# A change to a kernel

A Trainium2 kernel in raw Bass. Each change is traced through the code before it is run; then its result is given, and at the end why.

## The inputs

From the reference program:

~~~python
kernel_name = 'mk_gnn_preln_d2_gnn_r8_1206c7'
~~~

The reference program's inputs, by name, type and shape:

~~~text
x: float32 [12500, 256]
src: int32 [200000]
dst: int32 [200000]
edge_attr_16: float32 [200000, 16]
edge_attr_4: float32 [200000, 4]
L0_gnn_W_up0: float32 [64, 64]
L0_gnn_W_up1: float32 [64, 64]
L0_gnn_M1: float32 [16, 64]
L0_gnn_M2: float32 [64, 64]
L0_gnn_M3: float32 [64, 64]
L0_gnn_M4: float32 [64, 256]
L0_gnn_W_lin0: float32 [64, 64]
L0_gnn_W_lin1: float32 [64, 64]
L0_gnn_Wsc0: float32 [64, 64]
L0_gnn_Wsc1: float32 [64, 64]
L0_gnn_Wc0: float32 [64, 5]
L0_gnn_Wc1: float32 [64, 4]
L0_gnn_WB0: float32 [64, 64]
L0_gnn_WB1: float32 [64, 64]
L0_gnn_gamma0: float32 [64]
L0_gnn_beta0: float32 [64]
L0_gnn_gamma1: float32 [64]
L1_gnn_W1: float32 [256, 256]
L1_gnn_al1: float32 [4, 64]
L1_gnn_ar1: float32 [4, 64]
L1_gnn_b1: float32 [256]
L1_gnn_W2: float32 [256, 256]
L1_gnn_al2: float32 [4, 64]
L1_gnn_ar2: float32 [4, 64]
L1_gnn_b2: float32 [256]
~~~

## The kernel

This version passes the check below. Parts that the changes do not touch are left out, as marked.

~~~python
from contextlib import ExitStack
import numpy as np
import concourse.bass as bass
from concourse import mybir
F32, I32, BF16 = mybir.dt.float32, mybir.dt.int32, mybir.dt.bfloat16
ALU, ACT = mybir.AluOpType, mybir.ActivationFunctionType
X = mybir.AxisListType.X
P = 128
N, E, C, H, HID, R = 12500, 200000, 64, 4, 64, 16
D = 4 * C
NT = -(-N // P)
NP_ = NT * P
# ... lines 13 to 15 left out
HALF = 4 * P
SBT = 32
SB = -(-E // (SBT * P))
T = SB * SBT
EP = T * P
TG = 14
TP = T // TG
CH = EP // P
GR = D + 2 * H
FR = D + H
SPARE = 4
# ... lines 27 to 30 left out
class Signal:
    def __init__(self, sem, per=1, inc=1, ahead=0):
        self.sem, self.per, self.inc, self.base = sem, per, inc, ahead * per * inc
    def at(self, i, k=None, back=0):
        k = (self.per if k is None else k) - back * self.per
        return i * (self.per * self.inc) + (self.base + k * self.inc)
class Count:
    def __init__(self, sem):
        self.sem, self.n = sem, 0
    def up(self, ins):
        ins.then_inc(self.sem, 1)
        self.n += 1
        return self.n
def bc(ap, dim, shape):
    return ap.unsqueeze(dim).to_broadcast(shape)
def col(ap, n):
    return bass.IndirectOffsetOnAxis(ap=ap[:, n:n + 1], axis=0)
# ... lines 48 to 53 left out
def program(nc, a, out):
    q = Shared()
    q.a, q.out, q.sems = a, out, []
    top = ExitStack()
    with top:
# ... lines 59 to 62 left out
        def sb(ctx, name, shape, dt=F32):
            return ctx.enter_context(nc.sbuf_tensor(unique(name), shape, dt))
        def pb(ctx, name, shape, dt=F32):
            return ctx.enter_context(nc.psum_tensor(unique(name), shape, dt))
        def sem(name):
            q.sems.append(nc.alloc_semaphore(name=unique(name)))
            return q.sems[-1]
        def dram(name, shape, dt=F32):
            return nc.dram_tensor(name, shape, dt, kind="Internal").ap()
        q.sb, q.pb, q.sem = sb, pb, sem
        q.table0 = dram("table0", (NP_, D))
        q.table1 = dram("table1", (NP_, FR))
        q.hT_d = dram("hT_d", (P, 2, NP_))
# ... lines 76 to 88 stand in the diff
        q.lastpos = sb(top, "lastpos", [P, T])
        q.whole = sb(top, "whole", [P, T])
        q.start_f = sb(top, "start_f", [P, SB, P], BF16)
        q.start_b = sb(top, "start_b", [P, SB, P], BF16)
# ... lines 93 to 98 left out
        q.cut_f = sb(top, "cut_f", [P, P])
        q.upto = sb(top, "upto", [P, P])
        q.row_idx = sb(top, "row_idx", [P, P], I32)
        q.first_idx = sb(top, "first_idx", [P, P], I32)
# ... lines 103 to 108 stand in the diff
        layer0_edges(nc, q)
        cleared(nc, q)
        stitch(nc, q, q.sums0, D, "s0")
        layer0_update(nc, q)
# ... lines 113 to 120 left out
def structure(nc, q):
    a, sb, pb = q.a, q.sb, q.pb
    line = a["dst_line"]
    with ExitStack() as c:
        ii = sb(c, "ii", [P, P], I32)
        d, dp, dn = (sb(c, n, [TP, TG, P], I32) for n in ("d", "dp", "dn"))
        same, pos, lp = (sb(c, n, [TP, TG, P]) for n in ("same", "pos", "lp"))
# ... lines 128 to 130 left out
        hi, lo = (sb(c, n, [TP, TG]) for n in ("hi", "lo"))
        oh = sb(c, "oh", [TP, 2, TG, P], BF16)
        cnt, cum, zero = (sb(c, n, [P, P]) for n in ("cnt", "cum", "zero"))
        m = [sb(c, f"m{k}", [P, SB, P], I32) for k in range(2)]
# ... lines 135 to 143 stand in the diff
        own = Count(q.sem("st_pool"))
        made = {}
        lay = [(src, dst, g0) for src, dst in ((lp, q.lastpos), (same, q.whole)) for g0 in range(0, TG, 4)]
        flat = lambda x: x[:, :, :].rearrange("p g e -> p (g e)")[:, ::-1]
        with nc.Block() as block:
            @block.gpsimd
            def _(eng):
                eng.iota(ii[:, :], pattern=[[1, P]], base=0, channel_multiplier=0).then_inc(s_io, 1)
                n = own.up(eng.memset(q.ident[:, :], 0.0))
                eng.wait_ge(own.sem, n)
# ... lines 154 to 156 left out
                eng.wait_ge(own.sem, n)
                eng.affine_select(out=q.upper[:, :], in_=q.upper[:, :], compare_op=ALU.is_gt, fill=0.0, base=0,
                                  pattern=[[1, P]], channel_multiplier=-1).then_inc(s_up, 1)
                eng.iota(fi_i[:, :], pattern=[[TP * P, TG]], base=0, channel_multiplier=P).then_inc(s_fi, 1)
                eng.iota(q.node_id[:, :], pattern=[[P, P]], base=0, channel_multiplier=1).then_inc(s_nid, 1)
                eng.wait_ge(s_nid, 1)
            @block.vector
            def _(eng):
# ... lines 165 to 186 left out
                    made["oh"] = dv.up(eng.tensor_tensor(oh[:, j, :, :], bc(v[:, :], 2, [TP, TG, P]),
                                                         bc(q.iota_f[:TP, :], 1, [TP, TG, P]), ALU.is_equal))
# ... lines 189 to 191 left out
                made["lp"] = n = dv.up(eng.tensor_tensor_scan(flat(lp), flat(same), flat(pos), 0.0, ALU.mult, ALU.add))
# ... lines 193 to 208 left out
                eng.wait_ge(dv.sem, f)
                eng.tensor_copy(q.fix_idx[:, :], fi[:, :])
                made["whole"] = dv.up(eng.tensor_copy(same[:, :, :], bc(wh[:, :], 2, [TP, TG, P])))
# ... lines 212 to 217 stand in the diff
                    eng.wait_ge(s_lp, x + 1)
                    made["lay"].append(dv.up(eng.tensor_copy(
                        dst[:, g0 * TP:g1 * TP].rearrange("p (g t) -> p g t", t=TP), ps[x % 2][:, 0:g1 - g0, 0:TP])))
                eng.wait_ge(s_c, 32)
                eng.tensor_tensor(q.samep[:, :], c0[:, :], c1[:, :], ALU.is_equal)
                eng.tensor_copy(q.chunk_node[:, :], c0[:, 0:1])
                for x, mask in enumerate((q.start_f, q.start_b)):
                    if x == 0:
                        eng.wait_ge(s_m0, 64)
                    eng.wait_ge(s_m1, 64 * (x + 1))
# ... lines 228 to 234 left out
            def _(eng):
                view = lambda o: line[o:o + EP].rearrange("(g p e) -> p g e", p=TP, e=P)
                for x, o in ((dp, 0), (d, 1), (dn, 2)):
                    eng.dma_start(x[:, :, :], view(o)).then_inc(s_d, 16)
                for x, o in ((c0, 1), (c1, 0)):
                    eng.dma_start(x[:, :], line[o:o + EP].rearrange("(p e) -> p e", p=P)).then_inc(s_c, 16)
                mview = lambda o: line[o:o + EP].rearrange("(s t e) -> t s e", t=SBT, e=P)
                for h in range(H):
                    eng.dma_start(m[0][h * SBT:(h + 1) * SBT, :, :], mview(1)).then_inc(s_m0, 16)
                for h in range(H):
                    eng.dma_start(m[1][h * SBT:(h + 1) * SBT, :, :], mview(0)).then_inc(s_m1, 16)
                eng.wait_ge(dv.sem, made["z"])
                eng.dma_start(q.er_start.rearrange("(p e) h -> p (e h)", p=P), z[:, :]).then_inc(s_z, 16)
# ... lines 248 to 253 stand in the diff
                eng.wait_ge(dv.sem, made["oh"])
                for g in range(TG):
                    ins = eng.matmul(hist[:, :], oh[:, 0, g, :], oh[:, 1, g, :], start=g == 0, stop=g == TG - 1)
                ins.then_inc(s_hist, 1)
                eng.wait_ge(s_up, 1)
                eng.wait_ge(dv.sem, made["cum"])
                eng.matmul(pre[:, :], q.upper[:, :], cum[:, P - 1:P], start=True, stop=True).then_inc(s_pre, 1)
                eng.wait_ge(s_id, 1)
                eng.wait_ge(dv.sem, made["cut"])
                eng.transpose(hist[:, :], cum[:, :], q.ident[:, :]).then_inc(s_cumT, 1)
                for x, (src, dst, g0) in enumerate(lay):
                    eng.wait_ge(dv.sem, max(made["lp"] if src is lp else made["whole"], made["lay"][x - 2] if x > 1 else 0))
# ... lines 266 to 268 left out
def layer0_nodes(nc, q):
    a, sb, pb = q.a, q.sb, q.pb
    B = 3
    with ExitStack() as c:
# ... lines 273 to 279 left out
        up = [sb(c, f"up{b}", [P, 2, D]) for b in range(B)]
        pT = [pb(c, f"pT{b}", [P, 2, 2 * P]) for b in range(2)]
        pU = [pb(c, f"pU{b}", [P, 2, D]) for b in range(2)]
        s_wz, s_w = q.sem("n0_wz"), q.sem("n0_w")
        s_x, s_tab, s_hts = ([q.sem(f"n0_{n}{b}") for b in range(B)] for n in ("x", "tab", "hts"))
        s_end = [q.sem(f"n0_end{b}") for b in range(2)]
        s_mv, s_rs, s_z, s_le, s_pT, s_h, s_pU, s_up = (q.sem("n0_" + n) for n in ("mv", "rs", "z", "le", "pT", "h", "pU", "up"))
        dv = Count(q.sem("n0_dv"))
        xin = a["x"].rearrange("(i k p) d -> i p k d", k=2, p=P)
        table = q.table0.rearrange("(i k p) d -> i p k d", k=2, p=P)
        with nc.Block() as block:
# ... lines 291 to 314 left out
            def _(eng):
                for i in range(NPAIR):
                    if i > 1:
                        eng.wait_ge(s_le, i - 1)
                    for k in range(2):
                        eng.indirect_dma_start(out=ends[i % 2][:, k, :], out_offset=None, in_=a["dst_rows"],
                                               in_offset=col(q.cut_idx, 2 * i + k)).then_inc(s_end[i % 2], 16)
# ... lines 322 to 398 left out
def node_edges(nc, q):
    sb, pb = q.sb, q.pb
# ... lines 401 to 405 left out
        dv = Count(q.sem("ne_dv"))
# ... lines 407 to 427 left out
            def _(eng):
                eng.wait_ge(s_cut, 1)
                eng.transpose(tr[:, 0, :], cut[:, :], q.ident[:, :]).then_inc(s_cutT, 1)
                eng.wait_ge(s_made, 1)
                for k, x in enumerate((cum, beg, non)):
                    eng.transpose(tr[:, k, :], x[:, :], q.ident[:, :]).then_inc(s_T, 1)
            @block.sync
            def _(eng):
                eng.wait_ge(s_cum, 1)
                eng.dma_start(line(1), cum[:, :]).then_inc(s_out, 16)
                eng.dma_start(q.behind_d[0:1], non[0, 0:1]).then_inc(s_out, 16)
                eng.wait_ge(s_out, 32)
                eng.dma_start(beg[:, :], line(0)).then_inc(s_in, 16)
# ... lines 441 to 675 stand in the diff
    base, skip = (sums, 0) if gat else (q.sums0_x, q.spare)
    CK = T // 4
    with ExitStack() as c:
# ... lines 679 to 690 left out
        s_fac, s_exp, s_al, s_ff, s_dm, s_sum = (q.sem(f"{name}_{n}") for n in ("fac", "exp", "al", "ff", "dm", "sum"))
        s_out, s_fin = (q.sem(f"{name}_{n}") for n in ("out", "fin"))
        dv = Count(q.sem(f"{name}_dv"))
        made = {"used": [], "dme": [], "fu": [], "ou": []}
# ... lines 695 to 699 left out
        with nc.Block() as block:
            @block.sync
            def _(eng):
                eng.dma_start(tl[:, :, :], sums.rearrange("(g p e) c -> p g e c", p=TP, e=P)[:, :, P - 1, :]).then_inc(s_tl, 16)
            @block.vector
            def _(eng):
                made["cb"] = dv.up(eng.memset(cb[:, :, 0:1], 0.0))
                if gat:
# ... lines 708 to 711 left out
                    for x, gs in enumerate([g for g in fours for _ in range(2)]):
                        eng.wait_ge(s_dm, x + 1)
                        dst = (mT, dT)[x % 2]
# ... lines 715 to 815 left out
                def _(eng):
                    for k, x in enumerate((al, gm)):
                        eng.wait_ge(s_fac, k + 1)
                        eng.activation(x[:, :], x[:, :], ACT.Exp).then_inc(s_exp, 1)
                    for k, x in enumerate((hd, cp)):
                        eng.wait_ge(s_al, k + 1)
                        eng.activation(x[:, :, D + H:GR], x[:, :, D + H:GR], ACT.Exp).then_inc(s_exp, 1)
# ... lines 823 to 834 left out
def layer0_update(nc, q):
    a, sb, pb = q.a, q.sb, q.pb
    RB = 3
# ... lines 838 to 855 left out
        s_wz, s_w, s_sw, s_stat = (q.sem("up_" + n) for n in ("wz", "w", "sw", "stat"))
        s_row, s_hs = ([q.sem(f"up_{n}{b}") for b in range(RB)] for n in ("row", "hs"))
        s_st = [q.sem(f"up_st{b}") for b in range(2)]
        s_m, s_pG, s_gT, s_pA, s_sq, s_B, s_pO, s_o, s_bn, s_rt = (q.sem("up_" + n) for n in ("m", "pG", "gT", "pA", "sq", "B", "pO", "o", "bn", "rt"))
        dv = Count(q.sem("up_dv"))
        half = lambda k: slice(k * C, (k + 1) * C)
# ... lines 862 to 877 left out
                def load(g):
                    w = width(g)
                    for k in range(2):
                        n0 = 4 * g * P + k * w
                        for h in range(2):
                            eng.dma_start(hs[g % RB][half(k), h::2, 0:w], q.hT_d[half(h), :, n0:n0 + w]).then_inc(s_hs[g % RB], 16)
# ... lines 884 to 898 left out
            def _(eng):
                for g in range(NQUAD):
                    if g >= RB:
                        eng.wait_ge(s_pG, g - RB + 1)
                    for x, t in enumerate(tiles_of(g)):
                        eng.indirect_dma_start(out=rows[g % RB][:, x, :], out_offset=None, in_=q.sums0_x, element_offset=q.spare,
                                               in_offset=col(q.row_idx, t)).then_inc(s_row[g % RB], 16)
# ... lines 906 to 1049 left out
    a, sb, pb = q.a, q.sb, q.pb
    B = 3
# ... lines 1052 to 1063 left out
        s_w, s_we = q.sem("n1_w"), q.sem("n1_we")
        s_in, s_x1 = ([q.sem(f"n1_{n}{b}") for b in range(B)] for n in ("in", "x1"))
        s_tab, s_sc = ([q.sem(f"n1_{n}{b}") for b in range(2)] for n in ("tab", "sc"))
        s_n, s_pN, s_mv, s_rs, s_z, s_pZ, s_h, s_pF, s_f = (q.sem("n1_" + n) for n in ("n", "pN", "mv", "rs", "z", "pZ", "h", "pF", "f"))
        dv = Count(q.sem("n1_dv"))
# ... lines 1069 to 1075 left out
                def load(g):
                    w = size(g) // 2 * P
                    eng.dma_start(oT[g % B][:, :, 0:w], q.oT_d[g, :, :, 0:w]).then_inc(s_in[g % B], 16)
                    eng.dma_start(x[g % B][:, 0:size(g), :], nodes(a["x"], g)).then_inc(s_in[g % B], 16)
# ... lines 1080 to 1103 left out
            def _(eng):
                for g in range(NQUAD):
                    eng.wait_ge(s_f, g + 1)
                    for i, t in enumerate(tiles_of(g)):
                        eng.indirect_dma_start(out=q.er_start, out_offset=col(q.first_idx, t), in_=f[g % 2][:, i, FR:GR],
                                               in_offset=None, bounds_check=EP - 1, oob_is_err=False).then_inc(s_sc[g % 2], 16)
                for b in range(2):
                    eng.wait_ge(s_sc[b], scattered(NQUAD - 1 - (NQUAD - 1 - b) % 2))
# ... lines 1112 to 1161 left out
                def features(g):
                    eng.wait_ge(s_h, g + 1)
                    if g > 0:
                        eng.wait_ge(s_f, g)
                    for i in range(size(g)):
                        for j in range(2):
                            ins = eng.matmul(pF[:, i, 0:GR], hT[g % 2][:, j, i * P:(i + 1) * P], we[:, j, :], start=j == 0, stop=j == 1)
                    ins.then_inc(s_pF, 1)
# ... lines 1170 to 1210 left out
    a, sb, pb = q.a, q.sb, q.pb
    B = 3
    with ExitStack() as c:
        bias = sb(c, "bias", [P, D])
# ... lines 1215 to 1221 left out
        dv = Count(q.sem(f"o{n}_dv"))
# ... lines 1223 to 1237 left out
            s_x1, s_out = ([q.sem(f"o{n}_{y}{b}") for b in range(B)] for y in ("x1", "out"))
# ... lines 1239 to 1371 left out
                    def features(g):
                        eng.wait_ge(s_h, g + 1)
                        if g > 0:
                            eng.wait_ge(s_f, g)
                        for i in range(size(g)):
                            for j in range(2):
                                ins = eng.matmul(pF[:, i, 0:GR], hT[g % 2][:, j, i * P:(i + 1) * P], we[:, j, :], start=j == 0, stop=j == 1)
                        ins.then_inc(s_pF, 1)
# ... lines 1380 to 1386 left out
    sb = q.sb
# ... lines 1388 to 1393 left out
            def _(eng):
                eng.indirect_dma_start(out=ini[:, :], out_offset=None, in_=q.er_d, in_offset=col(q.chunk_node, 0)).then_inc(s_ini, 16)
            @block.sync
            def _(eng):
                eng.dma_start(ch[:, :, :].rearrange("p e h -> p (e h)"), q.er_start.rearrange("(p e) h -> p (e h)", p=P)).then_inc(s_ch, 16)
                for h in range(H):
                    eng.wait_ge(s_held, h + 1)
                    eng.dma_start(q.er_edge.rearrange("h (p e) -> h p e", p=P)[h, :, :], held[:, h, :]).then_inc(s_out, 16)
                eng.wait_ge(s_out, 16 * H)
            @block.vector
            def _(eng):
                eng.wait_ge(s_ini, 16)
                eng.wait_ge(s_ch, 16)
                for h in range(H):
                    eng.tensor_tensor_scan(held[:, h, :], q.samep[:, :], ch[:, :, h], ini[:, h:h + 1], ALU.mult, ALU.add).then_inc(s_held, 1)
def gat_edges(nc, q, n):
    a, sb, pb = q.a, q.sb, q.pb
    NQ = SBT // 4
    with ExitStack() as c:
        er = sb(c, f"er_g{n}", [P, SB, P])
        ix = sb(c, f"ix_g{n}", [P, 2, SBT], I32)
        gb = sb(c, f"gb_g{n}", [P, 2, SBT, FR])
# ... lines 1416 to 1418 left out
        sel = sb(c, f"sel_g{n}", [P, 2, 4, P])
        ost = sb(c, f"ost_g{n}", [P, 2, 4, GR])
        pE = pb(c, f"pE{n}", [P, P])
        pW = pb(c, f"pW{n}", [P, 2, P])
        po = [pb(c, f"po{k}_{n}", [P, 2, 512]) for k in range(2)]
        nm = lambda x: f"{x}_g{n}"
        s_er = q.sem(nm("er"))
        s_ix = [Signal(q.sem(nm(f"ix{p}")), inc=16) for p in range(2)]
        s_g = [Signal(q.sem(nm(f"g{p}")), per=SBT, inc=16) for p in range(2)]
        s_elc = Signal(q.sem(nm("elc")))
        s_elT = Signal(q.sem(nm("elT")))
        s_d = Signal(q.sem(nm("d")))
        s_w = Signal(q.sem(nm("w")))
        s_wT = Signal(q.sem(nm("wT")))
        s_we = Signal(q.sem(nm("we")))
        s_msg = Signal(q.sem(nm("msg")), per=NQ)
        s_sum = Signal(q.sem(nm("sum")), per=2 * NQ, ahead=2)
        s_ev = Signal(q.sem(nm("ev")), per=2 * NQ, ahead=1)
        s_st = [Signal(q.sem(nm(f"st{p}")), per=NQ // 2, inc=16, ahead=1) for p in range(2)]
        dv = Signal(q.sem(nm("dv")), per=6)
        out_v = q.sums1.rearrange("(b j p) c -> b p j c", j=4, p=P)
        def over(eng, body, first=None):
            if first:
                first()
            with eng.Fori(0, SB // 2) as i:
                for p in range(2):
                    body(i * 2 + p, i, p, False)
            body(SB - 1, SB // 2, 0, True)
        assert SB % 2 == 1
        PREP = (NQ - 2, NQ - 1)
        with nc.Block() as block:
# ... lines 1450 to 1512 left out
            def _(eng):
# ... lines 1514 to 1527 left out
                def body(s, i, p, last):
# ... lines 1529 to 1540 left out
            def _(eng):
# ... lines 1542 to 1558 left out
                def body(s, i, p, last):
                    eng.wait_ge(s_we.sem, s_we.at(s))
                    for k in range(1, NQ + 1):
# ... lines 1562 to 1566 left out
                        eng.tensor_tensor(f, f, bc(gb[:, p, tl, D:FR], 3, [P, 4, H, C]), ALU.mult).then_inc(s_msg.sem, 1)
# ... lines 1568 to 1570 left out
def kernel(**inputs):
# ... lines 1572 to 1577 left out
    src, dst = _np.asarray(inputs["src"]), _np.asarray(inputs["dst"])
# ... lines 1579 to 1581 left out
    rbf = _np.concatenate([_np.asarray(inputs["edge_attr_16"]), _np.zeros((pad + SPARE * 1024, R), _np.float32)])
    sh = _np.concatenate([_np.asarray(inputs["edge_attr_4"]), _np.zeros((pad + SPARE * 1024, 4), _np.float32)])
    arrays = {
        "x": _np.concatenate([x, _np.zeros((NP_ - N, D), x.dtype)]),
# ... lines 1586 to 1592 stand in the diff
        if k[:2] in ("L0", "L1"):
            arrays[k] = _np.asarray(v)
    arrays["L1_gnn_W1"] = by_plane(arrays["L1_gnn_W1"].T).T
# ... lines 1596 to 1602 left out
~~~

## The check

Each version is built for the chip and then run in the instruction-level simulator with its race detector on. The run must end, and the outputs must be finite and agree with the reference within bounds. A version can fail by a data race, a semaphore race, a deadlock, NaN or inf, wrong values, a read of memory that it has not written, or a refusal by the build. The simulator fills memory that was never written with NaN and refuses most reads of bytes that still belong to an earlier tile. The race detector takes semaphore waits and drains, with what follows from them, as order. Queue order serves between TensorE's matmuls and transposes, except in the row-tile case below; on another engine it does not order a compute instruction's write after an earlier compute instruction's read, whatever the distance. It also counts as data races, when nothing orders them, two engines on one PSUM bank and 32-partition quadrant, reads included; two matmuls from different row tiles of one tiling mode into one bank and quadrant; and two Pool instructions in which different Q7 cores both read or both write the same 16 partitions, the cores being counted from each operand's start partition. A wait on an engine's compute instruction covers its earlier compute instructions. Most reads of SBUF or PSUM bytes last written under another tensor's name are refused, padding included.

## Change 1, to the kernel above

~~~diff
--- before.py
+++ after.py
@@ -76,13 +76,14 @@
         q.oT_d = dram("oT_d", (NQUAD, P, 4, 2 * P))
         q.x1_d = dram("x1_d", (NP_, D))
         q.er_d = dram("er_d", (NP_, H))
-        q.sums0_x = dram("sums0", (8 * P + EP, D))
-        q.sums0 = q.sums0_x[8 * P:, :]
-        q.spare = 8 * P * D
+        q.sums0_x = dram("sums0", (4 * P + EP, D))
+        q.sums0 = q.sums0_x[4 * P:, :]
+        q.spare = 4 * P * D
         q.sums1 = dram("sums1", (EP, GR))
         q.er_start = dram("er_start", (EP, H))
         q.behind_d = dram("behind", (1 + P * P,))
         q.er_edge = dram("er_edge", (H, EP))
+        q.pos_d = dram("pos_d", (5, EP + SPARE * 8 * P), BF16)
         q.iota_f = sb(top, "iota_f", [P, P])
         q.ident = sb(top, "ident", [P, P])
         q.upper = sb(top, "upper", [P, P])
@@ -103,6 +104,7 @@
         q.some = sb(top, "some", [P, P])
         q.eps_c = sb(top, "eps_c", [P, 1])
         q.stat = sb(top, "stat", [P, 4])
+        q.steps = sb(top, "steps", [5, P], BF16)
         structure(nc, q)
         layer0_nodes(nc, q)
         node_edges(nc, q)
@@ -135,9 +137,14 @@
         eq = sb(c, "eq", [P, SB, P], BF16)
         c0, c1 = (sb(c, n, [P, CH], I32) for n in ("c0", "c1"))
         z = sb(c, "z", [P, CH * H])
+        mp, one = (sb(c, n, [TP, TG, P], BF16) for n in ("mp", "one"))
+        prow = (oh[:, 0, :, :], oh[:, 1, :, :], mp[:, :, :], one[:, :, :], one[:, :, :])
+        n2, nl = (sb(c, n, [1, P], I32) for n in ("n2", "nl"))
+        nrow = sb(c, "nrow", [1, 5, P], BF16)
         ps = [pb(c, f"ps_s{k}", [P, 4, P]) for k in range(2)]
+        sq_i, sl_i = dn, dp
         hist, pre = pb(c, "hist", [P, P]), pb(c, "pre", [P, 1])
-        s_d, s_m0, s_m1, s_c, s_z = (q.sem("st_" + n) for n in ("d", "m0", "m1", "c", "z"))
+        s_d, s_m0, s_m1, s_c, s_z, s_pos = (q.sem("st_" + n) for n in ("d", "m0", "m1", "c", "z", "pos"))
         s_io, s_id, s_up, s_fi, s_nid = (q.sem("st_" + n) for n in ("io", "id", "up", "fi", "nid"))
         s_hist, s_pre, s_cumT, s_lp = (q.sem("st_" + n) for n in ("hist", "pre", "cumT", "lp"))
         dv = Count(q.sem("st_dv"))
@@ -212,6 +219,22 @@
                 eng.wait_ge(s_cumT, 1)
                 eng.tensor_copy(q.cut_f[:, :], hist[:, :])
                 eng.tensor_copy(q.cut_idx[:, :], hist[:, :])
+                k = dv.up(eng.tensor_tensor(sq_i[:, :, :], lp[:, :, :], lp[:, :, :], ALU.mult))
+                f = dv.up(eng.tensor_tensor(n2[:, :], q.iota_f[0:1, :], q.iota_f[0:1, :], ALU.mult))
+                eng.memset(prow[3], 1.0)
+                eng.memset(nrow[:, 0:2, :], 1.0)
+                eng.tensor_scalar(prow[2], lp[:, :, :], -2.0, None, ALU.mult)
+                eng.tensor_copy(nrow[:, 2, :], q.iota_f[0:1, :])
+                eng.wait_ge(dv.sem, k)
+                k = dv.up(eng.tensor_scalar(sl_i[:, :, :], sq_i[:, :, :], 127, None, ALU.bitwise_and))
+                eng.wait_ge(dv.sem, f)
+                f = dv.up(eng.tensor_scalar(nl[:, :], n2[:, :], 127, None, ALU.bitwise_and))
+                eng.wait_ge(dv.sem, k)
+                eng.tensor_copy(prow[1], sl_i[:, :, :])
+                made["prow"] = dv.up(eng.tensor_tensor(prow[0], sq_i[:, :, :], sl_i[:, :, :], ALU.subtract))
+                eng.wait_ge(dv.sem, f)
+                eng.tensor_copy(nrow[:, 4, :], nl[:, :])
+                made["nrow"] = dv.up(eng.tensor_tensor(nrow[:, 3, :], n2[:, :], nl[:, :], ALU.subtract))
                 made["lay"] = []
                 for x, (src, dst, g0) in enumerate(lay):
                     g1 = min(g0 + 4, TG)
@@ -248,6 +271,13 @@
                 eng.wait_ge(dv.sem, made["m1"])
                 for h in range(H):
                     eng.dma_start(m[1][h * SBT:(h + 1) * SBT, :, :], mview(2)).then_inc(s_m1, 16)
+                eng.wait_ge(dv.sem, made["prow"])
+                for r in range(5):
+                    eng.dma_start(q.pos_d[r, 0:EP].rearrange("(g p e) -> p g e", p=TP, e=P), prow[r]).then_inc(s_pos, 16)
+                    eng.dma_start(q.pos_d[r, EP:].rearrange("(p e) -> p e", e=P), one[0:SPARE * 8, 0, :]).then_inc(s_pos, 16)
+                eng.wait_ge(dv.sem, made["nrow"])
+                eng.dma_start(q.steps[:, :], nrow[0:1, :, :]).then_inc(s_pos, 16)
+                eng.wait_ge(s_pos, 176)
                 eng.wait_ge(s_z, 16)
             @block.tensor
             def _(eng):
@@ -441,235 +471,277 @@
 def layer0_edges(nc, q):
     a, sb, pb = q.a, q.sb, q.pb
     B = 4
+    K = 2 * B
     with ExitStack() as c:
-        m1 = sb(c, "m1", [2 * R, 2 * HID])
-        m23 = sb(c, "m23", [2 * HID, 2, 2 * HID])
+        m1 = sb(c, "m1", [4 * R, 2 * HID])
+        m23 = sb(c, "m23", [2 * HID, 2, HID])
         m4 = sb(c, "m4", [2 * HID, D])
-        at = sb(c, "at", [2 * R, B, HALF])
+        at = sb(c, "at", [4 * R, 2, HALF])
         sh = sb(c, "sh", [P, B, 8, 4])
         ix = sb(c, "ix", [P, B, 8], I32)
+        pos = sb(c, "pos", [5, 2, SBT // 2, P], BF16)
         gb = sb(c, "gb", [P, B, 8, 4, C])
-        r = sb(c, "r", [P, 2, HALF])
-        r3 = sb(c, "r3", [P, 2, HALF])
-        t02 = sb(c, "t02", [P, 2, 4, 2, C])
-        sel = sb(c, "sel", [P, 2, 4, P])
+        r = [sb(c, f"r{n}", [P, 2, HALF]) for n in range(2)]
+        r3 = sb(c, "r3", [P, 2, 2, HALF])
+        sel = sb(c, "sel", [P, 4, 4, P])
         msg = sb(c, "msg", [P, 2, 4, 4, C])
-        dots = sb(c, "dots", [P, 4, 4, 3, C])
-        tmp = sb(c, "tmp", [P, 4, 3, C])
+        tmp = sb(c, "tmp", [P, 2, 4, 4, C])
+        dots = sb(c, "dots", [P, 4, 3, C])
         qd = sb(c, "qd", [P, 4, C])
-        p1 = sb(c, "p1", [P, 4, C])
         ost = sb(c, "ost", [P, 2, 4, D])
-        pm = [pb(c, f"pm{k}", [P, HALF]) for k in range(2)]
+        pm = pb(c, "pm", [P, 2, HALF])
         pt = [pb(c, f"pt{k}", [P, 4, D]) for k in range(2)]
         po = pb(c, "po", [P, 4, D])
         s_wz, s_w, s_m4 = (q.sem("l0_" + n) for n in ("wz", "w", "m4"))
-        s_at = [Signal(q.sem(f"at{g}"), inc=16) for g in range(B)]
-        s_at[0].base = 16
+        s_at = [Signal(q.sem(f"at{m}"), inc=16, ahead=1 - m) for m in range(2)]
+        s_pos = [Signal(q.sem(f"pos{m}"), inc=16) for m in range(2)]
         s_sh = [Signal(q.sem(f"sh{g}"), inc=16) for g in range(B)]
         s_ix = [Signal(q.sem(f"ix{g}"), inc=16) for g in range(B)]
         s_g = [Signal(q.sem(f"g{g}"), per=8, inc=16) for g in range(B)]
-        s_dot = Signal(q.sem("dot"), per=2 * B)
-        s_mm = Signal(q.sem("mm"), per=3 * B)
-        s_si = Signal(q.sem("si"), per=3 * B)
+        s_mm = Signal(q.sem("mm"), per=6)
+        s_si = Signal(q.sem("si"), per=6)
         s_mm.base = s_si.base = 3
-        s_t = Signal(q.sem("t"), per=2 * B)
-        s_ts = Signal(q.sem("ts"), per=2 * B)
-        s_msg = Signal(q.sem("msg"), per=2 * B, ahead=1)
-        s_sum = Signal(q.sem("sum"), per=2 * B, ahead=1)
-        s_ev = Signal(q.sem("ev"), per=2 * B, ahead=1)
+        s_pt = Signal(q.sem("pt"), per=K)
+        s_ts = Signal(q.sem("ts"), per=K)
+        s_dd = Signal(q.sem("dd"), per=K)
+        s_sel = Signal(q.sem("sel"), per=K, ahead=1)
+        s_msg = Signal(q.sem("msg"), per=K, ahead=1)
+        s_sum = Signal(q.sem("sum"), per=K, ahead=1)
+        s_ev = Signal(q.sem("ev"), per=K, ahead=1)
         s_st = [Signal(q.sem(f"st{k}"), per=B, inc=16, ahead=1) for k in range(2)]
-        dv = Signal(q.sem("dv"), per=2 * B * 7)
-        s1_of = lambda g, ts: bc(sh[:, g, ts, 1:4], 3, [P, 4, 3, C])
+        dv = Signal(q.sem("dv"), per=K * 8, ahead=1)
         out_v = q.sums0_x.rearrange("(b j p) c -> b p j c", j=4, p=P)
+        pos_v = q.pos_d.rearrange("r (s t e) -> r s t e", t=SBT // 2, e=P)
+        hid = lambda h: slice(h * HID, (h + 1) * HID)
+        group = lambda k: ((k - 1) // 2) % B
+        pair = lambda k: ((k - 1) // 4) % 2
+        def over(eng, body):
+            with eng.Fori(0, SB - 1) as i:
+                body(i, False)
+            body(SB - 1, True)
         with nc.Block() as block:
             @block.sync
             def _(eng):
                 for s in s_st:
                     eng.sem_inc(s.sem, s.base)
-                def load(i, g):
+                def features(i, m):
+                    eng.dma_start(at[:, m, :], a["rbf"][i * 2 + m, :, :]).then_inc(s_at[m].sem, 16)
+                def positions(i, m):
+                    eng.dma_start(pos[:, m, :, :], pos_v[:, i * 2 + m, :, :]).then_inc(s_pos[m].sem, 16)
+                def edges(i, g):
                     eng.dma_start(ix[:, g, :], a["src_cols"][i * B + g, :, :]).then_inc(s_ix[g].sem, 16)
-                    eng.dma_start(at[:, g, :], a["rbf"][i * B + g, :, :]).then_inc(s_at[g].sem, 16)
                     eng.dma_start(sh[:, g, :, :].rearrange("p t k -> p (t k)"), a["sh"][i * B + g, :, :]).then_inc(s_sh[g].sem, 16)
-                def store(i, k):
-                    eng.wait_ge(s_ev.sem, s_ev.at(i, k))
-                    eng.nop(nofuse=True)
-                    eng.dma_start(out_v[i * (2 * B) + (k - 1), :, :, :], ost[:, k % 2, :, :]).then_inc(s_st[k % 2].sem, 16)
+                def body(i, last):
+                    for k in range(1, K + 1):
+                        eng.wait_ge(s_ev.sem, s_ev.at(i, k - 1))
+                        eng.nop(nofuse=True)
+                        eng.dma_start(out_v[i * K + (k - 1), :, :, :], ost[:, (k - 1) % 2, :, :]).then_inc(s_st[(k - 1) % 2].sem, 16)
+                        if k == 4:
+                            eng.wait_ge(s_mm.sem, s_mm.at(i, 1))
+                            eng.nop(nofuse=True)
+                            features(i + 1, 1)
+                        if k == 8 and not last:
+                            eng.wait_ge(s_mm.sem, s_mm.at(i, 4))
+                            eng.nop(nofuse=True)
+                            features(i + 2, 0)
+                        if k % 2 == 0 and not last:
+                            eng.wait_ge(s_msg.sem, s_msg.at(i, k))
+                            eng.nop(nofuse=True)
+                            edges(i + 1, group(k))
+                            if k in (4, 8):
+                                eng.wait_ge(s_sel.sem, s_sel.at(i, k))
+                                eng.nop(nofuse=True)
+                                positions(i + 1, pair(k))
                 for g in range(B):
-                    load(0, g)
+                    edges(0, g)
+                for m in range(2):
+                    features(0, m)
+                    positions(0, m)
                 eng.wait_ge(s_wz, 1)
                 for h in range(2):
-                    here = slice(h * HID, (h + 1) * HID)
-                    eng.dma_start(m1[h * R:(h + 1) * R, here], a["L0_gnn_M1"]).then_inc(s_w, 16)
-                    eng.dma_start(m4[here, :], a["L0_gnn_M4"]).then_inc(s_w, 16)
+                    for g in range(2):
+                        eng.dma_start(m1[(2 * g + h) * R:(2 * g + h + 1) * R, hid(h)], a["L0_gnn_M1"]).then_inc(s_w, 16)
+                    eng.dma_start(m4[hid(h), :], a["L0_gnn_M4"]).then_inc(s_w, 16)
                     for n in range(2):
-                        eng.dma_start(m23[here, n, here], a[f"L0_gnn_M{n + 2}"]).then_inc(s_w, 16)
-                with eng.Fori(0, SB) as i:
+                        eng.dma_start(m23[hid(h), n, :], a[f"L0_gnn_M{n + 2}"]).then_inc(s_w, 16)
+                eng.wait_ge(s_mm.sem, 1)
+                features(1, 0)
+                over(eng, body)
+                eng.wait_ge(s_ev.sem, s_ev.at(SB - 1, K))
+                eng.dma_start(out_v[SB * K, :, :, :], ost[:, K % 2, :, :]).then_inc(s_st[K % 2].sem, 16)
+                eng.wait_ge(s_st[0].sem, s_st[0].at(SB - 1) + 16)
+                eng.wait_ge(s_st[1].sem, s_st[1].at(SB - 1))
+                for m in range(2):
+                    eng.wait_ge(s_at[m].sem, 16 * (SB + 1))
+            @block.gpsimd
+            def _(eng):
+                def body(i, last):
                     for g in range(B):
-                        store(i, 2 * g + 1)
-                        store(i, 2 * g + 2)
-                        eng.wait_ge(s_msg.sem, s_msg.at(i, 2 * g + 2))
+                        eng.wait_ge(s_ix[g].sem, s_ix[g].at(i))
+                        eng.wait_ge(s_msg.sem, s_msg.at(i, 2 * g + 2, back=1))
                         eng.nop(nofuse=True)
-                        load(i + 1, g)
-                for k in (1, 2):
-                    store(SB - 1, 2 * B + k)
-                    eng.wait_ge(s_st[k % 2].sem, s_st[k % 2].at(SB - 1, B + 1))
-                for g in range(B):
-                    for s in (s_ix[g], s_sh[g]):
-                        eng.wait_ge(s.sem, s.at(SB))
-                    eng.wait_ge(s_at[g].sem, 16 * (SB + 1))
-            @block.gpsimd
-            def _(eng):
-                def gathers(i, g):
-                    eng.wait_ge(s_ix[g].sem, s_ix[g].at(i))
-                    eng.wait_ge(s_msg.sem, s_msg.at(i, 2 * g + 2, back=1))
-                    eng.nop(nofuse=True)
-                    for j in range(8):
-                        eng.indirect_dma_start(out=gb[:, g, j, :, :].rearrange("p a c -> p (a c)"), out_offset=None,
-                                               in_=q.table0[:, :],
-                                               in_offset=bass.IndirectOffsetOnAxis(ap=ix[:, g, j:j + 1], axis=0)).then_inc(s_g[g].sem, 16)
-                def products(i, g):
-                    eng.wait_ge(s_g[g].sem, s_g[g].at(i))
-                    eng.wait_ge(s_sh[g].sem, s_sh[g].at(i))
-                    for k in (2 * g + 1, 2 * g + 2):
-                        ts = slice(4 * ((k - 1) % 2), 4 * ((k - 1) % 2) + 4)
-                        eng.wait_ge(s_msg.sem, s_msg.at(i, k - 4))
-                        eng.nop(nofuse=True)
-                        eng.tensor_tensor(dots[:, k % 4, :, :, :], gb[:, g, ts, 1:4, :], s1_of(g, ts), ALU.mult).then_inc(s_dot.sem, 1)
-                with eng.Fori(0, SB) as i:
-                    gathers(i, 0)
-                    for g in range(1, B):
-                        gathers(i, g)
-                        products(i, g - 1)
-                    products(i, B - 1)
+                        for j in range(8):
+                            eng.indirect_dma_start(out=gb[:, g, j, :, :].rearrange("p a c -> p (a c)"), out_offset=None,
+                                                   in_=q.table0[:, :],
+                                                   in_offset=bass.IndirectOffsetOnAxis(ap=ix[:, g, j:j + 1], axis=0)).then_inc(s_g[g].sem, 16)
+                over(eng, body)
             @block.tensor
             def _(eng):
-                eng.sem_inc(s_sum.sem, s_sum.base)
-                def mlp(n, g, parity):
-                    lhsT, rhs = ((m1[:, :], at[:, g, :]), (m23[:, 0, :], r[:, 0, :]), (m23[:, 1, :], r[:, 1, :]))[n]
-                    eng.matmul(pm[parity][:, :], lhsT, rhs, start=True, stop=True).then_inc(s_mm.sem, 1)
-                def paths(g, half):
+                eng.sem_inc(s_sum.sem, s_sum.base - 1)
+                def first_layer(m):
+                    for g in range(2):
+                        ins = eng.matmul(pm[:, g, :], m1[2 * R * g:2 * R * (g + 1), :], at[2 * R * g:2 * R * (g + 1), m, :], start=True, stop=True)
+                    ins.then_inc(s_mm.sem, 1)
+                def next_layer(n):
+                    for x, y in ((0, 0), (1, 1), (0, 1), (1, 0)):
+                        ins = eng.matmul(pm[hid(y), x, :], m23[hid(x), n, :], r[n][hid(x), y, :], start=True, stop=True)
+                    ins.then_inc(s_mm.sem, 1)
+                def paths(k):
+                    for j in range(2):
+                        for h in range(2):
+                            j0 = (2 * ((k - 1) % 2) + j) * P
+                            ins = eng.matmul(pt[k % 2][:, 2 * h + j, :], r3[hid(h), pair(k), group(k) % 2, j0:j0 + P], m4[hid(h), :], start=True, stop=True)
+                    ins.then_inc(s_pt.sem, 1)
+                def distances(k):
                     for j in range(4):
-                        h0 = HID * half
-                        ins = eng.matmul(pt[half][:, j, :], r3[h0:h0 + HID, g % 2, j * P:(j + 1) * P],
-                                         m4[h0:h0 + HID, :], start=True, stop=True)
-                    ins.then_inc(s_t.sem, 1)
+                        ins = eng.matmul(pm[:, 0, j * P:(j + 1) * P], pos[:, pair(k), 4 * ((k - 1) % 4) + j, :], q.steps[:, :], start=True, stop=True)
+                    ins.then_inc(s_dd.sem, 1)
                 def sums(i, k):
-                    eng.wait_ge(s_msg.sem, s_msg.at(i, k - 2))
+                    eng.wait_ge(s_msg.sem, s_msg.at(i, k))
+                    eng.wait_ge(s_sel.sem, s_sel.at(i, k))
                     eng.wait_ge(s_ev.sem, s_ev.at(i, k - 1))
                     for j in range(4):
-                        ins = eng.matmul(po[:, j, :], sel[:, k % 2, j, :], msg[:, k % 2, j, :, :].rearrange("p a c -> p (a c)"),
-                                         start=True, stop=True)
+                        eng.matmul(po[:, j, :], sel[:, k % 4, j, :], msg[:, k % 2, j, :, :].rearrange("p a c -> p (a c)"), start=True, stop=False)
+                        ins = eng.matmul(po[:, j, 2 * C:D], sel[:, k % 4, j, :], tmp[:, k % 2, j, 2:4, :].rearrange("p a c -> p (a c)"), start=False, stop=True)
                     ins.then_inc(s_sum.sem, 1)
                 eng.wait_ge(s_m4, 1)
                 eng.wait_ge(s_at[0].sem, 16)
-                for n in range(3):
-                    if n:
-                        eng.wait_ge(s_si.sem, n)
-                    mlp(n, 0, n % 2 == 0)
-                with eng.Fori(0, SB) as i:
-                    for g in range(B):
-                        x = 3 * g
-                        eng.wait_ge(s_at[(g + 1) % B].sem, s_at[(g + 1) % B].at(i))
-                        eng.wait_ge(s_si.sem, s_si.at(i, x))
-                        mlp(0, (g + 1) % B, x % 2)
-                        eng.wait_ge(s_msg.sem, s_msg.at(i, 2 * g - 1))
-                        paths(g, 0)
-                        eng.wait_ge(s_si.sem, s_si.at(i, x + 1))
-                        mlp(1, (g + 1) % B, (x + 1) % 2)
-                        sums(i, 2 * g + 1)
-                        eng.wait_ge(s_msg.sem, s_msg.at(i, 2 * g))
-                        paths(g, 1)
-                        eng.wait_ge(s_si.sem, s_si.at(i, x + 2))
-                        mlp(2, (g + 1) % B, x % 2)
-                        sums(i, 2 * g + 2)
-                for k in (1, 2):
-                    sums(SB - 1, 2 * B + k)
+                first_layer(0)
+                for n in range(2):
+                    eng.wait_ge(s_si.sem, n + 1)
+                    next_layer(n)
+                eng.wait_ge(s_si.sem, 3)
+                eng.wait_ge(s_pos[0].sem, 16)
+                paths(1)
+                distances(1)
+                def body(i, last):
+                    for k in range(1, K + 1):
+                        x = k if k < 5 else k - 1
+                        if not (last and k == K):
+                            eng.wait_ge(s_msg.sem, s_msg.at(i, k - 1))
+                            if k == 4:
+                                eng.wait_ge(s_pos[1].sem, s_pos[1].at(i))
+                                eng.wait_ge(s_si.sem, s_si.at(i, 3))
+                            if k == 8:
+                                eng.wait_ge(s_pos[0].sem, s_pos[0].at(i + 1))
+                                eng.wait_ge(s_si.sem, s_si.at(i, 6))
+                            paths(k + 1)
+                            eng.wait_ge(s_sel.sem, s_sel.at(i, k))
+                            if k not in (1, 5) and not (last and k > 5):
+                                eng.wait_ge(s_si.sem, s_si.at(i, x - 1))
+                            distances(k + 1)
+                        sums(i, k - 1)
+                        if k in (1, 5):
+                            if not (last and k == 5):
+                                m = 1 - pair(k)
+                                eng.wait_ge(s_at[m].sem, s_at[m].at(i, 1))
+                                eng.wait_ge(s_sel.sem, s_sel.at(i, k + 1))
+                                first_layer(m)
+                        elif k not in (4, 8) and not (last and k > 4):
+                            eng.wait_ge(s_si.sem, s_si.at(i, x - 1))
+                            eng.wait_ge(s_sel.sem, s_sel.at(i, k + 1))
+                            eng.nop(nofuse=True)
+                            next_layer((k - 2) % 4)
+                over(eng, body)
+                sums(SB - 1, K)
             @block.scalar
             def _(eng):
-                eng.sem_inc(s_ev.sem, s_ev.base)
-                def silu(n, g, parity):
-                    dst = (r[:, 0, :], r[:, 1, :], r3[:, g % 2, :])[n]
-                    eng.activation(dst, pm[parity][:, :], ACT.Silu).then_inc(s_si.sem, 1)
-                def scaled(i, g, half):
-                    k = 2 * g + 1 + half
-                    eng.wait_ge(s_t.sem, s_t.at(i, k))
-                    eng.wait_ge(s_msg.sem, s_msg.at(i, k - 2))
+                eng.sem_inc(s_ev.sem, s_ev.base - 1)
+                eng.sem_inc(s_sel.sem, s_sel.base)
+                def silu(n, m):
+                    dst = (r[0][:, :, :], r[1][:, :, :], r3[:, m, :, :])[n]
+                    eng.activation(dst, pm[:, :, :], ACT.Silu).then_inc(s_si.sem, 1)
+                def scaled(i, k):
+                    eng.wait_ge(s_pt.sem, s_pt.at(i, k))
                     for j in range(4):
-                        ins = eng.activation(t02[:, half, j, :, :],
-                                             pt[half][:, j, :].rearrange("p (a c) -> p a c", c=C)[:, 0:3:2, :],
-                                             ACT.Copy, scale=sh[:, g, 4 * half + j, 0:1])
+                        w = pt[k % 2][:, j, :].rearrange("p (a c) -> p a c", c=C)[:, 0:3:2, :]
+                        ins = eng.activation(w, w, ACT.Copy, scale=sh[:, group(k), 4 * ((k - 1) % 2) + j, 0:1])
                     ins.then_inc(s_ts.sem, 1)
+                def choose(i, k):
+                    eng.wait_ge(s_dd.sem, s_dd.at(i, k))
+                    eng.wait_ge(s_sum.sem, s_sum.at(i, k - 4))
+                    eng.activation(sel[:, k % 4, :, :], pm[:, 0, :].rearrange("p (j e) -> p j e", e=P), ACT.Relu, scale=-1.0, bias=1.0).then_inc(s_sel.sem, 1)
                 def evac(i, k):
                     eng.wait_ge(s_sum.sem, s_sum.at(i, k))
-                    eng.wait_ge(s_st[k % 2].sem, s_st[k % 2].at(i, (k + 1) // 2 - 1))
+                    eng.wait_ge(s_st[k % 2].sem, s_st[k % 2].at(i, (k + 2) // 2 - 1))
                     for j in (0, 2):
                         ins = eng.activation(ost[:, k % 2, j:j + 2, :], po[:, j:j + 2, :], ACT.Copy)
                     ins.then_inc(s_ev.sem, 1)
                 for n in range(3):
                     eng.wait_ge(s_mm.sem, n + 1)
-                    silu(n, 0, n % 2 == 0)
-                with eng.Fori(0, SB) as i:
-                    for g in range(B):
-                        x = 3 * g
-                        eng.wait_ge(s_mm.sem, s_mm.at(i, x + 1))
-                        silu(0, g + 1, x % 2)
-                        eng.wait_ge(s_sh[g].sem, s_sh[g].at(i))
-                        scaled(i, g, 0)
-                        eng.wait_ge(s_mm.sem, s_mm.at(i, x + 2))
-                        silu(1, g + 1, (x + 1) % 2)
-                        evac(i, 2 * g + 1)
-                        scaled(i, g, 1)
-                        eng.wait_ge(s_mm.sem, s_mm.at(i, x + 3))
-                        silu(2, g + 1, x % 2)
-                        evac(i, 2 * g + 2)
-                for k in (1, 2):
-                    evac(SB - 1, 2 * B + k)
+                    silu(n, 0)
+                eng.wait_ge(s_sh[0].sem, 16)
+                scaled(0, 1)
+                choose(0, 1)
+                def body(i, last):
+                    for k in range(1, K + 1):
+                        x = k if k < 5 else k - 1
+                        if not (last and k == K):
+                            if k % 2 == 0:
+                                eng.wait_ge(s_sh[group(k + 1)].sem, s_sh[group(k + 1)].at(i + k // K))
+                            scaled(i, k + 1)
+                            choose(i, k + 1)
+                        evac(i, k - 1)
+                        if k not in (4, 8) and not (last and k > 4):
+                            eng.wait_ge(s_mm.sem, s_mm.at(i, x))
+                            silu((k - 1) % 4, 1 - pair(k))
+                over(eng, body)
+                evac(SB - 1, K)
             @block.vector
             def _(eng):
-                eng.memset(m1[:, :], 0.0)
-                eng.memset(m23[:, :, :], 0.0).then_inc(s_wz, 1)
-                eng.wait_ge(s_w, 128)
+                eng.memset(m1[:, :], 0.0).then_inc(s_wz, 1)
+                eng.sem_inc(dv.sem, dv.base)
+                eng.wait_ge(s_w, 160)
                 eng.tensor_scalar(m4[:, 3 * C:D], m4[:, 3 * C:D], float(np.float32(1.0) / np.sqrt(np.float32(3.0))), None, ALU.mult).then_inc(s_m4, 1)
-                eng.memset(sel[:, :, :, :], 0.0)
+                eng.memset(sel[:, 0, :, :], 0.0)
+                eng.memset(tmp[:, :, :, :, :], 0.0)
                 eng.memset(msg[:, :, :, :, :], 0.0).then_inc(s_msg.sem, s_msg.base)
-                with eng.Fori(0, SB) as i:
+                def body(i, last):
                     n = 0
                     def own(ins):
                         nonlocal n
                         n += 1
                         ins.then_inc(dv.sem, 1)
                         return n
-                    for k in range(1, 2 * B + 1):
-                        g, half, b = (k - 1) // 2, (k - 1) % 2, k % 2
-                        ts = slice(4 * half, 4 * half + 4)
+                    for k in range(1, K + 1):
+                        g, b = group(k), k % 2
+                        ts = slice(4 * ((k - 1) % 2), 4 * ((k - 1) % 2) + 4)
                         x0 = gb[:, g, ts, 0, :]
                         x1 = gb[:, g, ts, 1:4, :]
-                        s1 = s1_of(g, ts)
-                        w = pt[half][:, :, :].rearrange("p t (a c) -> p t a c", c=C)
-                        eng.wait_ge(s_sum.sem, s_sum.at(i, k))
-                        eng.tensor_tensor(sel[:, b, :, :], bc(q.lastpos[:, bass.ds(i * SBT + 4 * (k - 1), 4)], 2, [P, 4, P]),
-                                          bc(q.iota_f[:, :], 1, [P, 4, P]), ALU.is_equal)
-                        if half == 0:
+                        s1 = bc(sh[:, g, ts, 1:4], 3, [P, 4, 3, C])
+                        w = pt[b][:, :, :].rearrange("p t (a c) -> p t a c", c=C)
+                        if k % 2 == 1:
                             eng.wait_ge(s_g[g].sem, s_g[g].at(i))
                             eng.wait_ge(s_sh[g].sem, s_sh[g].at(i))
-                        eng.wait_ge(s_msg.sem, s_msg.at(i, k - 1))
-                        eng.wait_ge(s_dot.sem, s_dot.at(i, k))
-                        k2 = own(eng.tensor_tensor(qd[:, :, :], dots[:, k % 4, :, 0, :], dots[:, k % 4, :, 1, :], ALU.add))
+                        eng.wait_ge(dv.sem, dv.at(i, n))
+                        k1 = own(eng.tensor_tensor(dots[:, :, :, :], x1, s1, ALU.mult))
+                        eng.wait_ge(s_ts.sem, s_ts.at(i, k))
+                        k2 = own(eng.tensor_tensor(w[:, :, 1, :], x0, w[:, :, 1, :], ALU.mult))
+                        eng.wait_ge(dv.sem, dv.at(i, k1))
+                        k3 = own(eng.tensor_tensor(qd[:, :, :], dots[:, :, 0, :], dots[:, :, 1, :], ALU.add))
+                        eng.wait_ge(s_sum.sem, s_sum.at(i, k - 2))
                         eng.wait_ge(dv.sem, dv.at(i, k2))
-                        k3 = own(eng.tensor_tensor(qd[:, :, :], qd[:, :, :], dots[:, k % 4, :, 2, :], ALU.add))
-                        eng.wait_ge(s_ts.sem, s_ts.at(i, k))
-                        k4 = own(eng.tensor_tensor(p1[:, :, :], x0, w[:, :, 1, :], ALU.mult))
+                        k4 = own(eng.tensor_tensor(msg[:, b, :, 1:4, :], bc(w[:, :, 1, :], 2, [P, 4, 3, C]), s1, ALU.mult))
                         eng.wait_ge(dv.sem, dv.at(i, k3))
-                        k5 = own(eng.tensor_tensor(qd[:, :, :], qd[:, :, :], w[:, :, 3, :], ALU.mult))
-                        eng.wait_ge(dv.sem, dv.at(i, k4))
-                        k6 = own(eng.tensor_tensor(msg[:, b, :, 1:4, :], bc(p1[:, :, :], 2, [P, 4, 3, C]), s1, ALU.mult))
-                        k7 = own(eng.tensor_tensor(tmp[:, :, :, :], x1, bc(t02[:, half, :, 1, :], 2, [P, 4, 3, C]), ALU.mult))
-                        k8 = own(eng.tensor_tensor(msg[:, b, :, 0, :], x0, t02[:, half, :, 0, :], ALU.mult))
-                        eng.wait_ge(dv.sem, dv.at(i, k7))
-                        eng.tensor_tensor(msg[:, b, :, 1:4, :], msg[:, b, :, 1:4, :], tmp[:, :, :, :], ALU.add)
+                        k5 = own(eng.tensor_tensor(qd[:, :, :], qd[:, :, :], dots[:, :, 2, :], ALU.add))
+                        k6 = own(eng.tensor_tensor(tmp[:, b, :, 1:4, :], x1, bc(w[:, :, 2, :], 2, [P, 4, 3, C]), ALU.mult))
+                        k7 = own(eng.tensor_tensor(tmp[:, b, :, 0, :], x0, w[:, :, 0, :], ALU.mult))
+                        eng.wait_ge(dv.sem, dv.at(i, k5))
+                        k8 = own(eng.tensor_tensor(msg[:, b, :, 0, :], qd[:, :, :], w[:, :, 3, :], ALU.mult))
                         eng.wait_ge(dv.sem, dv.at(i, k8))
-                        eng.tensor_tensor(msg[:, b, :, 0, :], msg[:, b, :, 0, :], qd[:, :, :], ALU.add).then_inc(s_msg.sem, 1)
+                        eng.tensor_tensor(msg[:, b, :, 0:2, :], msg[:, b, :, 0:2, :], tmp[:, b, :, 0:2, :], ALU.add).then_inc(s_msg.sem, 1)
                     assert n == dv.per
+                over(eng, body)
 def stitch(nc, q, sums, cw, name):
     sb, pb = q.sb, q.pb
     gat = cw > D
@@ -1586,7 +1658,7 @@
         "src_cols": srcp.reshape(EP // 1024 + SPARE, 8, P).transpose(0, 2, 1),
         "dst_rows": dstp.reshape(T, P),
         "dst_line": _np.concatenate([_np.full(1, -1, dst.dtype), dstp, _np.full(1, -2, dst.dtype)]),
-        "rbf": rbf.reshape(EP // 1024 + SPARE, 2, HALF, R).transpose(0, 1, 3, 2).reshape(-1, 2 * R, HALF),
+        "rbf": rbf.reshape(-1, 2, 2, 2, 2 * P, R).transpose(0, 1, 3, 5, 2, 4).reshape(-1, 4 * R, HALF),
         "sh": sh.reshape(EP // 1024 + SPARE, 8, P, 4).transpose(0, 2, 1, 3).reshape(-1, P, 32),
     }
     for k, v in inputs.items():
~~~

### Trace

1. Diff, in order.
 - DRAM: `sums0_x` shrinks to `4*P + EP` rows with `q.spare = 4*P*D`; `pos_d` (5 bf16 rows) is new.
 - Top pool: `q.steps` [5,P] bf16.
 - `structure`: `mp`, `one`, `n2`, `nl`, `nrow`, alias `prow` over `oh`, aliases `sq_i, sl_i = dn, dp`, semaphore `s_pos`; vector arithmetic, eleven DMAs.
 - `layer0_edges`: rewritten. `pm` has two banks, `pt` 2x2, `po` 2. Signals `s_pt`, `s_dd` and `s_sel` are new; the products move from Pool to Vector, the selector to TensorE plus ScalarE, and results are stored one item late.
 - Host: `rbf` is regrouped into [64,512] blocks.

2. Is the selector exact? Rows of `prow` are l²-low, low, -2l, 1, 1. `nrow` holds 1, 1, n, n²-low, low. The dot product is (l-n)². High parts are multiples of 128 up to 16128 and low parts are at most 127. 2l is at most 254. All are exact in bf16, and PSUM sums in fp32. Relu(1-d) gives 1 only at d=0. The view `"(g p e) -> p g e"` matches `lp` [112,14,128].

3. Hazards in `structure`. `sq_i` overwrites `dn` after `wait_ge(s_cumT, 1)`. That transpose waited on `made["cut"]`, after the hist matmuls, so early vector readers of `dn`, `dp` and PE readers of `oh` should be finished. The lines that make `cut` are left out. `sl_i` waits k, `nl` waits f, and `prow[0]` waits k again. The DMA wait on `made["prow"]` covers the earlier memset and `mp`. DMA count: 5·2·16+16=176, as waited. The tail view is 32x128=4096=`SPARE*8*P`. `steps` takes [1,5,P] into [5,P]: equal element counts, different rank.

4. Does `structure` still fit? Bytes per partition: `m` 50176, `eq` 12544, `c0,c1` 12544, `z` 25088, six [TG,P] tensors 43008, `oh` 7168, `start_*` 25088, `lastpos, whole` 12544, `samep` 6272 if fp32: 194432. Some fourteen [P,P] tensors add 7168, giving 201600. The change adds 7168+1280+1024+256=9728: 211328. Small tensors add a few hundred. The Trainium skill's SBUF page gives about 208 KiB, 212992. It fits narrowly; lines 93-98 and 128-130 are not shown, so this stays a residual risk. In `layer0_edges` the total does not grow materially.

5. PSUM: `pm` 2, `pt` 4, `po` 2 banks: exactly 8. Row tiles: `first_layer` sends 32-row tile g to bank g. `next_layer` sends 64-row tile x to bank x. `paths` sends half h to slots 2h+j, bank h. `distances` uses row tile 0 into bank 0. No bank receives two row tiles of one mode without order.

6. Layout. Host columns are khalf·256+e and rows (2g+h)R. Edge tile is 4·khalf+2h+j; `j0=(2*khalf+j)*P` and slot `2*h+j` agree. `next_layer` swaps half and group; twice restores them. The block count is 200/2=100. The largest read is `features(48+1,1)` at 99, in range.

7. `po` accumulation. `start=True` on j, then `start=False` on columns 2C:D of the same j, adds because the bits were just set. j=1's start clears the bank's bits, not data, and j=0 is already finished. By the PSUM page of the Trainium skill this adds correctly. `msg[0:2]` gets `tmp[0:2]` on Vector, 2:4 on the PE: the old sum. w0 and w2 are scaled by s0 in PSUM, w1 is multiplied by x0. Each vector op has at most one PSUM input.

8. Does `distances` overwrite unread `pm`? At k=2 it waits `s_sel.at(i,2)` and `s_si.at(i,1)`, the silu of k=1. At k=4 it waits si 3. k=5 has no MLP before it. k=6 waits si 4, k=8 si 6. In the last trip k=6,7 skip, as `first_layer` at 5 was skipped. MLP matmuls wait `s_sel.at(i,k+1)`, so `choose` has read bank 0. Closed for first, middle and last trips.

9. `pt`. `paths(k+1)` waits `s_msg.at(i,k-1)`, whose final add follows every read of that buffer; the ScalarE scaling was awaited through `s_ts`. `r3[:,1]` is rewritten at k=3 after `mm`, with `paths(8)` of the prior trip earlier on PE. Both close.

10. Vector. n reaches 8 per item and 64 per trip. `dots` is rewritten after `dv.at(i,n)`, covering k3 and k5 of the previous item. k4 waits k2, k5 waits k3, k8 waits k5, the final add waits k8. `msg` and `tmp` slots wait `s_sum.at(i,k-2)`. For item 1 that is value 7, given by `sem_inc`, so is the memset ordered? k4 also waits dv k2, a later Vector instruction, which covers the memsets.

11. Late stores. ev begins at 7 and `evac(0,0)` makes 8, matching `s_ev.at(0,0)`. Item 0 reads zeroed `sel[:,0]`, `msg[:,0]`, `tmp[:,0]`, and goes to block 0, the spare. Item k goes to block iK+k; the last is block 392 of 393. `evac(8)` waits four stores in buffer 0: items 0,2,4,6. One store per parity is in flight. The end value 64+49·64+16 matches.

12. Input reuse. `at[0]`: after `s_mm≥1`, then `s_mm.at(i,4)`; PE waits 16i+32. Transfers: 50 each, equal to `SB+1`. `pos[0]` for i+1 is loaded at k=4 after sel 4 and needed at k=8; `pos[1]` at k=8, needed at k=4. `edges` waits the item's `msg`; gathers and `scaled` precede it. Weights: 10 DMAs, 160.

13. Cycle? ScalarE k needs `paths(k+1)`; PE k needs msg k-1, sel k and silu k-1; Vector k needs sum k-2; `evac(k-1)` needs store k-3, issued at sync k-2. At k=8, `scaled(9)` needs `sh[0]` loaded at sync k=2 and pos[0] from k=4. Every need points backwards. Last trip: `sums(48,8)` and `evac(48,8)` close the pipe.

14. Weighing: no certain fault was found. The riskiest new access is `distances` into `pm` bank 0, shared with the MLP; `eng.wait_ge(s_si.sem, s_si.at(i, x - 1))` and the `s_sel` wait close it. Residuals are SBUF room in `structure`, the rank of the `steps` DMA, and the spare rows, whose handling is partly hidden. A pass is expected.

Verdict before the run: it passes the check (chance of passing: 80 in 100).

### Result

The version passed the check. It also gave the right result on a Trainium2 chip.

## Why change 1 passed

A near version failed with a data race:

~~~text
RaceCondition: Single-core race (core 0)
WRITE(sel_1) without proper synchronization with prior op WRITE(sel_1) which is DVE instruction #513, but this WRITE is only synchronized with DVE instructions through #512.
Prior Instruction I-4183 : DVE Memset out=[dt.float32@sel_1_set:[[2048, 128], [1, 2048]]] mode=Const constant=0 
Current Instruction I-3892 : ACT Activation wait:S[sum_1]>=5 out=[dt.float32@sel_1_set+512:[[2048, 128], [1, 512]]] in=[dt.float32@pm_1_set:[[1024, 128], [1, 512]], 1, -1, 0] func=ActivationFunctionType.Relu  update:S[sel_2]++1
~~~

From that version to this one:

~~~diff
--- before.py
+++ after.py
@@ -77,7 +77,7 @@
         q.x1_d = dram("x1_d", (NP_, D))
         q.er_d = dram("er_d", (NP_, H))
-        q.sums0_x = dram("sums0", (8 * P + EP, D))
-        q.sums0 = q.sums0_x[8 * P:, :]
-        q.spare = 8 * P * D
+        q.sums0_x = dram("sums0", (4 * P + EP, D))
+        q.sums0 = q.sums0_x[4 * P:, :]
+        q.spare = 4 * P * D
         q.sums1 = dram("sums1", (EP, GR))
         q.er_start = dram("er_start", (EP, H))
@@ -536,5 +536,5 @@
                         eng.wait_ge(s_ev.sem, s_ev.at(i, k - 1))
                         eng.nop(nofuse=True)
-                        eng.dma_start(out_v[i * K + k, :, :, :], ost[:, (k - 1) % 2, :, :]).then_inc(s_st[(k - 1) % 2].sem, 16)
+                        eng.dma_start(out_v[i * K + (k - 1), :, :, :], ost[:, (k - 1) % 2, :, :]).then_inc(s_st[(k - 1) % 2].sem, 16)
                         if k == 4:
                             eng.wait_ge(s_mm.sem, s_mm.at(i, 1))
@@ -569,5 +569,5 @@
                 over(eng, body)
                 eng.wait_ge(s_ev.sem, s_ev.at(SB - 1, K))
-                eng.dma_start(out_v[SB * K + 1, :, :, :], ost[:, K % 2, :, :]).then_inc(s_st[K % 2].sem, 16)
+                eng.dma_start(out_v[SB * K, :, :, :], ost[:, K % 2, :, :]).then_inc(s_st[K % 2].sem, 16)
                 eng.wait_ge(s_st[0].sem, s_st[0].at(SB - 1) + 16)
                 eng.wait_ge(s_st[1].sem, s_st[1].at(SB - 1))
@@ -704,5 +704,5 @@
                 eng.wait_ge(s_w, 160)
                 eng.tensor_scalar(m4[:, 3 * C:D], m4[:, 3 * C:D], float(np.float32(1.0) / np.sqrt(np.float32(3.0))), None, ALU.mult).then_inc(s_m4, 1)
-                eng.memset(sel[:, :, :, :], 0.0)
+                eng.memset(sel[:, 0, :, :], 0.0)
                 eng.memset(tmp[:, :, :, :, :], 0.0)
                 eng.memset(msg[:, :, :, :, :], 0.0).then_inc(s_msg.sem, s_msg.base)
~~~

The fragile place is the start of `sel`. Vector zeroes it for item 0, and ScalarE refills it in `choose`. Slot `k % 4` is guarded by `s_sum.at(i, k - 4)`. For `choose(0, 1)` that is 8 - 3 = 5, and TensorE's `sem_inc(s_sum.sem, s_sum.base - 1)` already gives 7, so the wait says nothing about Vector. Items 2 and 3 need 6 and 7, equally free.

The near version had `eng.memset(sel[:, :, :, :], 0.0)`. Its message shows exactly this: a 2048-element memset, then a Relu activation at offset 512 (slot 1) with `wait:S[sum_1]>=5`, unordered.

Here `eng.memset(sel[:, 0, :, :], 0.0)` leaves slots 1 to 3 to ScalarE alone. Slot 0 is first refilled by `choose(0, 4)`, which waits for 8. Only `sums(0, 0)` supplies the eighth count, after `s_msg.at(0, 0)` = 8. That count comes from the last memset, `msg`, and a wait on it covers the earlier `sel` memset. The chain also puts item 0's matmul read before the refill.

The rule, that only waits and what follows from them order two engines, comes from the check's text, and the message applies it.

The trace in hindsight. The forecast was right, but no step decided this place. Step 10 asked whether the memsets are ordered and answered for `msg` and `tmp`, which Vector itself rewrites. Step 11 noted that item 0 reads zeroed `sel[:,0]` but never followed ScalarE's first writes, where waits 5, 6 and 7 are pre-paid and 8 is real. Step 14 named `pm` bank 0 instead, which is closed but is not where the near version broke.

Steps 3, 4 and 14 rested partly on left-out lines. The pass settles the doubts about space in `structure`, the rank of the `steps` DMA, and the spare rows.

To carry over. When a pipeline's semaphores are pre-incremented and a start-up memset covers a ring buffer that another engine refills, compute the first wait value for each slot. If the pre-increment already meets it and no other wait puts the refill after the memset, keep the memset off that slot or add such a wait.
